# A change to a kernel

A Trainium2 kernel in raw Bass. Each change is traced through the code before it is run; then its result is given, and at the end why.

## The inputs

From the reference program:

~~~python
kernel_name = 'mk_vit_tower_d2_tok_img1024_r4_1f72a9'
~~~

The reference program's inputs, by name, type and shape:

~~~text
x: float32 [64, 3, 168, 168]
L0_tok_pixel_masks: float32 [4, 1, 168, 168]
L0_tok_conv_w: float32 [256, 3, 14, 14]
L0_tok_class_emb: float32 [256]
L0_tok_la_ln_q_g: float32 [256]
L0_tok_la_ln_q_b: float32 [256]
L0_tok_la_wq: float32 [256, 256]
L0_tok_la_ln_kv_g: float32 [256]
L0_tok_la_ln_kv_b: float32 [256]
L0_tok_la_wkv: float32 [256, 512]
L0_tok_la_proj_w: float32 [256, 256]
L0_tok_la_proj_b: float32 [256]
L0_tok_ga_ln_q_g: float32 [256]
L0_tok_ga_ln_q_b: float32 [256]
L0_tok_ga_wq: float32 [256, 256]
L0_tok_ga_ln_kv_g: float32 [256]
L0_tok_ga_ln_kv_b: float32 [256]
L0_tok_ga_wkv: float32 [256, 512]
L0_tok_ga_proj_w: float32 [256, 256]
L0_tok_ga_proj_b: float32 [256]
L0_tok_mod_w: float32 [256, 256]
L0_tok_mod_b: float32 [256]
L0_attn_W_Iq: float32 [128, 256]
L0_attn_W_Ik: float32 [128, 256]
L0_attn_W_Iw: float32 [4, 256]
L0_attn_gate_bias: float32 [4]
L0_attn_head_importance_bias: float32 [16]
L0_attn_W_q: float32 [256, 256]
L0_attn_W_k: float32 [256, 256]
L0_attn_W_v: float32 [256, 256]
L0_attn_W_gv: float32 [256, 256]
L0_attn_W_go: float32 [256, 256]
L0_attn_W_o: float32 [256, 256]
L0_ffn_g1: float32 [256]
L0_ffn_g2: float32 [256]
L0_ffn_Wq: float32 [256, 256]
L0_ffn_Wkc: float32 [64, 256]
L0_ffn_Wvc: float32 [64, 256]
L0_ffn_Wo: float32 [256, 256]
L0_ffn_Wr: float32 [8, 256]
L0_ffn_expert_bias: float32 [8]
L0_ffn_sW1: float32 [256, 256]
L0_ffn_sW2: float32 [256, 256]
L0_ffn_sW3: float32 [256, 256]
L0_ffn_eW1: float32 [8, 256, 256]
L0_ffn_eW2: float32 [8, 256, 256]
L0_ffn_eW3: float32 [8, 256, 256]
L1_attn_W_Q: float32 [8, 256, 32]
L1_attn_W_K: float32 [8, 256, 32]
L1_attn_W_V: float32 [8, 256, 32]
L1_attn_W_G: float32 [256, 256]
L1_attn_W_O: float32 [256, 256]
L1_attn_gn_weight: float32 [256]
L1_attn_gn_bias: float32 [256]
L1_ffn_W1: float32 [1024, 256]
L1_ffn_b1: float32 [1024]
L1_ffn_W2: float32 [256, 1024]
L1_ffn_b2: float32 [256]
~~~

## The kernel

This version passes the check below. Parts that the changes do not touch are left out, as marked.

~~~python
from contextlib import ExitStack
import numpy as np
import concourse.bass as bass
from concourse import mybir
F32 = mybir.dt.float32
ALU = mybir.AluOpType
ACT = mybir.ActivationFunctionType
AX = mybir.AxisListType
P = 128
B = 64
HB = B // 2
T = 17
HW = 16
C = 256
PATCH_K = 588
K_REST = PATCH_K - 4 * P
NJ = 9
ITERS = 8
XC = NJ * P
# ... lines 20 to 27 left out
QC = C // 4
FIXED = T * 256 + T * T * 4 + NJ * C + 2 * T * 16
# ... lines 30 to 39 left out
       ("b1", 8), ("b2", 2)]
VCOL = {}
_n = 0
for _name, _k in VEC:
# ... lines 44 to 50 stand in the diff
    with ctx:
        def sb(name, shape):
            return ctx.enter_context(nc.sbuf_tensor(name, shape, F32))
        sems = {}
        def sem(name):
            if name not in sems:
                sems[name] = ctx.enter_context(nc.semaphore(name))
            return sems[name]
# ... lines 59 to 89 left out
        prodW = take(NJ * C)
        prods = [prodW[:, 0:T * QC], prodW[:, T * QC:2 * T * QC]]
# ... lines 92 to 99 left out
        kv_flat = take(NJ * 2 * KVS)
        kv_raw = kv_flat.rearrange("p (j s n) -> p j s n", j=NJ, s=2)
# ... lines 102 to 113 left out
        sc = take(NJ * 8)
        sm8 = take(8)
        qb8 = take(8)
        st10 = take(10)
# ... lines 118 to 120 left out
        exp_flat = take(9 * 3 * 512)
        w_exp = exp_flat.rearrange("p (e w k n) -> p e w k n", e=9, w=3, k=2)
# ... lines 123 to 126 left out
        w_mqa_flat, w_mo_flat, w_r_flat = take(2 * (C + P + QC)), take(512), take(16)
        w_mqa, w_mo = w2(w_mqa_flat), w2(w_mo_flat)
        w_mq, w_mk, w_mv = w_mqa[:, :, 0:C], w_mqa[:, :, C:C + P], w_mqa[:, :, C + P:C + P + QC]
# ... lines 130 to 135 left out
        w_f1 = exp_flat[:, 0:2048].rearrange("p (k n) -> p k n", k=2)
        w_f2 = exp_flat[:, 2048:4096].rearrange("p (k n) -> p k n", k=8)
        tern = exp_flat[:, 4096:8192]
        w_t1 = tern[:, 0:2048].rearrange("p (k n) -> p k n", k=2)
        w_t2 = tern[:, 2048:4096].rearrange("p (k n) -> p k n", k=8)
        gam = small[:, 400:410]
        hid = qkv_of[0][:, 0:16 * CH].rearrange("p (u k n) -> p u k n", u=2, k=8)
        class Mqa:
            def __init__(self, s):
                at_ = [0]
                def part(n):
                    at_[0] += n
                    return qkv_of[s][:, at_[0] - n:at_[0]]
                self.q = part(2 * NH).rearrange("p (m n) -> p m n", m=2)
                self.k = part(NH)
                self.v_flat = part(8 * QC)
# ... lines 152 to 160 left out
        Y4 = [6, 7, 0, 1]
# ... lines 162 to 168 left out
        NORM_BANKS = {"lnga": X4, "ln0": X4, "ln1": Y4, "rms1": Y4, "rms2": Y4, "ln2": X4, "ln3": X4}
# ... lines 170 to 177 left out
        def _(sp):
# ... lines 179 to 211 left out
            for e in range(9):
                load(w_exp[:, e], a["experts"][:, e], "w_exp_in")
# ... lines 214 to 230 left out
        def _(pe):
# ... lines 232 to 264 left out
            def window_kv(i, drained=()):
                pe.wait_ge(sem("conv_evac"), 6 * i + 6)
                waits(drained)
                for j in range(NJ):
# ... lines 269 to 278 left out
                for j in range(NJ):
# ... lines 280 to 331 left out
            def to_channels(name, s, src, nt, banks, ready, drained=()):
                waits(drained)
                pe.wait_ge(sem(ready), s + 1)
                for g in range((nt + 7) // 8):
                    for t in range(8 * g, min(8 * g + 8, nt)):
                        for r in range(2):
                            last = mm(ps[64 * r:64 * r + 64, banks[g], (t % 8) * QC:(t % 8 + 1) * QC]
                                      .rearrange("p (m b) -> p m b", m=2),
                                      src[:, t, 0:QC], spread[:, r], start=True, stop=True, skip_group_check=True)
# ... lines 341 to 351 left out
            def global_kv(s):
                if s == 0:
# ... lines 354 to 359 left out
                    for q in range(4):
                        for k in range(2):
                            last = mm(ps[32 * q:32 * q + 32, 3, 0:QC], small[:, 16 + 64 * k:16 + 64 * k + 32],
# ... lines 363 to 367 left out
            def class_output(s):
                to_channels("gagg", s, small[:, 272:336].unsqueeze(1), 1, X4, "gatt_done", [("gkv_used", 8 * s + 8)])
# ... lines 370 to 383 left out
            def att0_channels(s):
                to_channels("att0", s, qkv(s, 256), T, Y4, "att0_done", [("win_done", ITERS), ("moe_used", 4 * s)])
            def att0_output(s):
                linear("wo", s, w_o, oT, CH, Y4, lambda c: [("att0_gated", 2 * s + c + 1)], [("att0_used", 3 * s + 3)])
                norm_stats("ln1", s, hT, CH, lambda c: [("wo_used", 4 * s + 2 * c + 2)], [("wo_used", 4 * s + 4)])
            def mqa_scores(s):
                t_ = mqa_of[s]
                linear("mq", s, w_mq, yT, CH, Y4, lambda c: [norm("rms1", s, "out", c + 1)],
                       [norm("ln1", s, "out", 2), ("w_ffn_in", 48)])
                pe.wait_ge(sem("mq_used"), 4 * s + 3)
                for c in range(2):
                    for k in range(2):
                        last = mm(ps[:, Y4[c], 0:CH], w_mk[:, k, :], yT[:, k, cols(s, c)],
                                  start=(k == 0), stop=(k == 1))
                    last.then_inc(sem("mk_ready"), 1)
                for g in range(8):
                    for k in range(2):
                        for j in range(4):
                            last = mm(ps[32 * j:32 * j + T, Y4[2], g * QC:(g + 1) * QC],
# ... lines 403 to 406 left out
                for i in range(HB):
                    for h in range(4):
                        r = 64 * (h % 2)
                        last = mm(ps[32 * h:32 * h + T, Y4[i // 16], (i % 16) * T:(i % 16 + 1) * T],
# ... lines 411 to 414 left out
            def mqa_weigh(s):
# ... lines 416 to 419 left out
                for g in range(8):
                    last = nc.tensor.transpose(ps[:, Y4[2 + g // 4], (g % 4) * P:(g % 4 + 1) * P],
# ... lines 422 to 425 left out
                for g in range(8):
                    for j in range(4):
                        w_ = t_.pT[32 * j:32 * j + T, g, :].rearrange("p (m r t) -> p r m t", m=2, r=2)
                        for r in range(2):
                            last = mm(ps[64 * r:64 * r + 64, Y4[j], 2 * T * g:2 * T * (g + 1)]
# ... lines 431 to 435 left out
            def att1_output(s):
                linear("mo", s, w_mo, oT, CH, Y4, lambda c: [("att1_used", 4 * s + 4)])
                norm_stats("rms2", s, xT, CH, lambda c: [("mo_used", 4 * s + 2 * c + 2)], [("mo_used", 4 * s + 4)])
            def router(s):
                after(pe, *norm("rms2", s, "out", 2))
                for t in range(5):
                    n = min(P, NH - t * P)
                    for k in range(2):
                        c0 = s * NH + t * P
                        last = mm(ps[0:n, Y4[0], t * NEXP:(t + 1) * NEXP], yT[:, k, c0:c0 + n], w_r[:, k, :],
                                  start=(k == 0), stop=(k == 1))
                last.then_inc(sem("logits_ready"), 1)
            def combine(s):
                pe.wait_ge(sem("combine_done"), s + 1)
                cw = small[:, 0:40].rearrange("p (t e) -> p t e", t=5)
                for t in range(5):
                    n = min(P, NH - t * P)
                    last = nc.tensor.transpose(ps[0:NEXP, Y4[1 + t // 4], (t % 4) * P:(t % 4) * P + n],
# ... lines 454 to 459 left out
            def experts(s, c, drained=()):
                base = 36 * s + 18 * c
                waits(drained)
                after(pe, "moe_used", 4 * s + 2 * c)
                for n in range(18 + 2):
                    if n < 18:
                        e, m = n // 2, n % 2
                        if n >= 2:
                            pe.wait_ge(sem("eh_ready"), base + n - 1)
                        for w in range(2):
                            for k in range(2):
                                last = mm(ps[:, 2 + 2 * (n % 2) + w, 0:CH], w_exp[:, e, w, k, m * P:(m + 1) * P],
                                          yT[:, k, cols(s, c)], start=(k == 0), stop=(k == 1))
                            if w == 0 and m == 0 and e < NEXP:
                                mm(ps[:, 6 + e % 2, 0:CH], sel[:, e * P:(e + 1) * P],
                                   cmbT[:, c * CH:(c + 1) * CH], start=True, stop=True)
                        last.then_inc(sem("eup_ready"), 1)
                    if n >= 2:
                        d = n - 2
                        e, k = d // 2, d % 2
                        pe.wait_ge(sem("eh_ready"), base + d + 1)
                        for m in range(2):
                            last = mm(ps[:, m, 0:CH], w_exp[:, e, 2, k, m * P:(m + 1) * P], eh[d % 3],
                                      start=(d == 0), stop=(d == 17))
                        last.then_inc(sem("edown"), 1)
# ... lines 485 to 488 left out
                          [("w_l1_in", 128), norm("ln2", s, "out", 2)])
            def retention_gate(s):
                linear("g", s, w_l1g, xT, CH, X4, lambda c: [], [("qkv2_used", 9 * s + 9)])
# ... lines 492 to 498 stand in the diff
                       [("att2_used", 3 * s + 3), ("gam_used", 1)])
            def mlp(s):
                pe.wait_ge(sem("tern_done"), 1)
# ... lines 502 to 504 left out
                for c in range(2):
                    k0 = 2 * s + c
                    for f in range(8):
                        after(pe, "hid_done", 8 * k0 + f - 3)
                        for k in range(2):
                            last = mm(ps[:, Y4[f % 4], 0:CH], w_t1[:, k, f * P:(f + 1) * P],
# ... lines 511 to 547 left out
            experts(0, 0)
            experts(0, 1)
# ... lines 550 to 554 left out
            retention_gate(0)
            mqa_weigh(1)
            att1_output(1)
            router(1)
# ... lines 559 to 568 stand in the diff
            att2_output(1)
            mlp(1)
        @block.scalar
        def _(act):
# ... lines 573 to 576 left out
            def window_rstd(i):
                act.wait_ge(sem("var10"), i + 1)
                A(st10, st10, ACT.Ln).then_inc(sem("ln10"), 1)
                act.wait_ge(sem("ln10"), i + 1)
                A(st10, st10, ACT.Exp, scale=-0.5).then_inc(sem("rstd10"), 1)
# ... lines 582 to 584 left out
            def conv_evac(i):
                for g in range(2 * NCG):
                    c, m = g // 2, g % 2
                    pc = slice(c * CONV_N, (c + 1) * CONV_N)
                    act.wait_ge(sem("conv_ready"), 6 * i + g + 1)
                    if g == 0:
                        after(act, "sums_ready", i)
                    A(patch_emb[:, m, pc], ps[:, g % 2, 0:CONV_N], ACT.Copy)
# ... lines 593 to 599 stand in the diff
                for j in range(NJ):
                    act.wait_ge(sem("kv_ready"), 9 * i + j + 1)
                    b = 2 + 2 * (j % 2)
# ... lines 603 to 623 left out
            def images_evac(name, s, dst, n, nt, banks, gate=False):
                for g in range((nt + 1) // 2):
# ... lines 626 to 629 left out
                    if gate:
                        A(to[:, :, 0:3 * QC], src[:, :, 0:3 * QC], ACT.Copy)
                        last = A(to[:, :, 3 * QC:4 * QC], src[:, :, 3 * QC:4 * QC], ACT.Sigmoid)
# ... lines 633 to 635 left out
            def channels_evac(name, s, banks):
                for g in range(3):
                    n = min(8, T - 8 * g)
                    act.wait_ge(sem(name + "_ready"), 3 * s + g + 1)
                    c0 = s * NH + 8 * g * HB
                    A(oT[:, :, c0:c0 + n * HB].rearrange("p m (t b) -> p m t b", t=n),
                      ps[:, banks[g], 0:n * QC].rearrange("p (t m b) -> p m t b", t=n, m=2),
                      ACT.Copy).then_inc(sem(name + "_used"), 1)
# ... lines 644 to 675 left out
            def class_output(s):
                act.wait_ge(sem("gagg_ready"), s + 1)
                A(oT[:, :, s * NH:s * NH + HB], ps[:, 2, 0:QC].rearrange("p (m b) -> p m b", m=2),
# ... lines 679 to 688 left out
            def att_exp(name, s, nh, scale):
                act.wait_ge(sem(name + "_max"), s + 1)
                A(S[:, 0:T * T * nh], S[:, 0:T * T * nh], ACT.Exp, scale=scale).then_inc(sem(name + "_exp"), 1)
            def att0_channels(s):
                channels_evac("att0", s, Y4)
# ... lines 694 to 696 left out
            def mqa_scores(s):
                t_ = mqa_of[s]
                for c in range(2):
                    for m in range(2):
                        act.wait_ge(sem("mq_ready"), 4 * s + 2 * c + m + 1)
                        A(t_.q[:, m, c * CH:(c + 1) * CH], ps[:, Y4[2 * c + m], 0:CH],
                          ACT.Copy).then_inc(sem("mq_used"), 1)
                for c in range(2):
                    act.wait_ge(sem("mk_ready"), 2 * s + c + 1)
                    A(t_.k[:, c * CH:(c + 1) * CH], ps[:, Y4[c], 0:CH], ACT.Copy).then_inc(sem("mk_used"), 1)
                act.wait_ge(sem("mv_ready"), s + 1)
                A(t_.v_flat, ps[:, Y4[2], :], ACT.Copy).then_inc(sem("mv_used"), 1)
            def mqa_exp(s):
                t_ = mqa_of[s]
                act.wait_ge(sem("att1_max"), s + 1)
                A(t_.p3[:, :, 0:T], t_.p3[:, :, 0:T], ACT.Exp, scale=QC ** -0.5).then_inc(sem("att1_exp"), 1)
            def mqa_weigh(s):
                t_ = mqa_of[s]
                for b in range(2):
                    act.wait_ge(sem("mpT_ready"), 2 * s + b + 1)
                    A(t_.pT[:, 4 * b:4 * b + 4, :], ps[:, Y4[2 + b], :].rearrange("p (g n) -> p g n", g=4),
                      ACT.Copy).then_inc(sem("mpT_used"), 1)
                for b in range(4):
                    act.wait_ge(sem("att1_ready"), 4 * s + b + 1)
                    to = oT[:, :, s * NH:(s + 1) * NH].rearrange("p m (t g j) -> p m t g j", g=8, j=4)
                    A(to[:, :, :, :, b],
                      ps[:, Y4[b], 0:8 * 2 * T].rearrange("p (b m t) -> p m t b", b=8, m=2),
# ... lines 724 to 729 left out
                act.wait_ge(sem("rw_max"), s + 1)
                A(small[:, 40:80], small[:, 40:80], ACT.Exp).then_inc(sem("rw_exp"), 1)
            def combine(s):
# ... lines 733 to 746 stand in the diff
                images_evac("qkv2", s, qkv(s, 192), 192, T, X4)
            def retention_gate(s):
                for c in range(2):
# ... lines 750 to 752 left out
            def group_norm(s):
                act.wait_ge(sem("gn_var"), s + 1)
                A(S[:, 0:34], S[:, 0:34], ACT.Ln).then_inc(sem("gn_ln"), 1)
                act.wait_ge(sem("gn_ln"), s + 1)
                A(S[:, 0:34], S[:, 0:34], ACT.Exp, scale=-0.5).then_inc(sem("gn_rstd"), 1)
            def mlp(s):
                norm_act("ln3", s, hT, CH, lambda c: [("l1o_used", 4 * s + 2 * c + 2)])
                for c in range(2):
                    k0 = 2 * s + c
                    for f in range(8):
# ... lines 763 to 765 left out
                        A(hid[:, c, f, :], ps[:, Y4[f % 4], 0:CH], ACT.Relu,
# ... lines 767 to 789 left out
            att_exp("att0", 0, 4, 16 ** -0.5)
# ... lines 791 to 804 left out
            att1_output(0)
            att0_qkv(1)
            ln_exp_table()
# ... lines 808 to 814 stand in the diff
            retention_stats(0)
            att0_output(1)
            retention_qkv(0)
            mqa_scores(1)
            mqa_exp(1)
            mqa_weigh(1)
            att1_output(1)
            router(1)
# ... lines 823 to 833 stand in the diff
            mlp(0)
            group_norm(1)
            channels_evac("att2", 1, Y4)
            mlp(1)
        @block.vector
        def _(dve):
# ... lines 840 to 852 left out
            V.memset(ps[:, Y4[2], :], 0.0)
# ... lines 854 to 878 left out
            sc3 = sc.rearrange("p (j h) -> p j h", j=NJ)
            def window_sums(i):
# ... lines 881 to 883 left out
                link(V.tensor_reduce(red_sq, patch_emb.rearrange("p m (j n) -> p m n j", j=NJ), AX.X, ALU.add))
                link(V.tensor_scalar(red, red_sq, 1.0 / NJ, None, ALU.mult))
                V.tensor_copy(yT[:, :, s * NH + r * P:s * NH + (r + 1) * P], red)
# ... lines 887 to 893 stand in the diff
                V.tensor_copy(mean10[:, 0:NJ], kv_raw[:, :, 0, C])
                link(V.tensor_copy(mean10[:, NJ:NJ + 1], st[:, C:C + 1]))
                link(V.tensor_tensor(mean10, mean10, mean10, ALU.mult))
                link(V.tensor_tensor(st10, st[:, 300:310], mean10, ALU.subtract))
                V.tensor_scalar(st10, st10, 0.0, EPS_LN, ALU.max, ALU.add).then_inc(sem("var10"), 1)
                dve.wait_ge(sem("rstd10"), i + 1)
                link(V.scalar_tensor_tensor(out=q_win, in0=st[:, 0:C], scalar=st10[:, NJ:NJ + 1],
                                            in1=bias_row[:, 2 * C:3 * C], op0=ALU.mult, op1=ALU.add))
                prod3 = prodW.rearrange("p (j n) -> p j n", j=NJ)
                V.tensor_tensor(qk_tmp, q_win, bias_row[:, 0:C], ALU.mult)
                link(V.tensor_tensor(prod3, kv_raw[:, :, 0, 0:C],
                                     q_win.unsqueeze(1).to_broadcast([P, NJ, C]), ALU.mult))
                V.tensor_reduce(qb8, qk_tmp.rearrange("p (h d) -> p h d", h=8), AX.X, ALU.add)
                link(V.tensor_reduce(sc, prodW.rearrange("p (a d) -> p a d", d=32), AX.X, ALU.add))
                r9 = st10[:, 0:NJ].unsqueeze(2).to_broadcast([P, NJ, 8])
                link(V.tensor_tensor(sc3, sc3, r9, ALU.mult))
                link(V.tensor_tensor(sc3, sc3, qb8.unsqueeze(1).to_broadcast([P, NJ, 8]), ALU.add))
# ... lines 911 to 916 stand in the diff
                link(V.tensor_tensor(sc3, sc3, qb8.unsqueeze(1).to_broadcast([P, NJ, 8]), ALU.mult))
                link(V.tensor_tensor(sc3, sc3, r9, ALU.mult))
                link(V.tensor_tensor(prodW.rearrange("p (j h d) -> p j h d", j=NJ, h=8),
                                     kv_raw[:, :, 1, 0:C].rearrange("p j (h d) -> p j h d", h=8),
                                     sc3.unsqueeze(3).to_broadcast([P, NJ, 8, 32]), ALU.mult))
                link(V.tensor_reduce(qk_tmp, prodW.rearrange("p (j n) -> p n j", j=NJ), AX.X, ALU.add))
                V.tensor_tensor(aggW[:, i % 4, :], qk_tmp, bias_row[:, C:2 * C], ALU.add).then_inc(sem("win_done"), 1)
                dve.wait_ge(sem("win_done"), i + 1)
            def norm_dve(name, s, src, dst, n, eps, gain=None, drained=()):
# ... lines 926 to 929 left out
                for c in range(2):
# ... lines 931 to 939 left out
                    elif centred:
# ... lines 941 to 945 left out
                        x.append(mark(V.tensor_tensor(
                            dst[:, :, cc], src[:, :, cc],
                            ps[:, banks[2 * c], 0:n].unsqueeze(1).to_broadcast([P, 2, n]), ALU.subtract)))
# ... lines 949 to 952 left out
                for c in range(2):
# ... lines 954 to 956 left out
                    if centred:
                        need(x[c])
                        last = V.tensor_tensor(dst[:, :, cc], dst[:, :, cc],
                                               r.unsqueeze(1).to_broadcast([P, 2, n]), ALU.mult)
# ... lines 961 to 965 left out
            gq = small[:, 144:144 + QC]
            def class_query():
# ... lines 968 to 989 left out
                V.tensor_copy(gq, ps[:, 3, 0:QC]).then_inc(sem("gq_used"), 1)
# ... lines 991 to 1000 left out
            def global_attention(s):
                gkv = qkv(s, 128)[:, 0:HW, :]
                dve.wait_ge(sem("gkv_used"), 8 * s + 8)
                pa = prods[0][:, 0:HW * QC]
# ... lines 1005 to 1007 left out
                link(V.tensor_tensor(pa.rearrange("p (t n) -> p t n", t=HW), gkv[:, :, 0:QC],
                                     gq.unsqueeze(1).to_broadcast([P, HW, QC]), ALU.mult))
                link(V.tensor_reduce(gs, pa.rearrange("p (a d) -> p a d", d=32), AX.X, ALU.add))
                link(V.tensor_reduce(g2, gs.rearrange("p (t h) -> p h t", t=HW), AX.X, ALU.max))
                V.tensor_tensor(gs3, gs3, g2.unsqueeze(1).to_broadcast([P, HW, 2]),
                                ALU.subtract).then_inc(sem("gsc_max"), 1)
                dve.wait_ge(sem("gsc_exp"), s + 1)
                link(V.tensor_reduce(g2, gs.rearrange("p (t h) -> p h t", t=HW), AX.X, ALU.add))
                link(V.reciprocal(gi, g2))
                link(V.tensor_tensor(gs3, gs3, gi.unsqueeze(1).to_broadcast([P, HW, 2]), ALU.mult))
                link(V.tensor_tensor(pa.rearrange("p (t h d) -> p t h d", t=HW, h=2),
                                     gkv[:, :, QC:2 * QC].rearrange("p t (h d) -> p t h d", h=2),
                                     gs3.unsqueeze(3).to_broadcast([P, HW, 2, 32]), ALU.mult))
                V.tensor_reduce(small[:, 272:336], pa.rearrange("p (t n) -> p n t", t=HW), AX.X,
# ... lines 1022 to 1027 left out
            def rotate(x, nh, d, cs, sn):
                xv = x.rearrange("p t (h d) -> p t h d", h=nh)
                pv = prods[0].rearrange("p (t h d) -> p t h d", t=T, h=nh)
                h_ = d // 2
                half = [P, T, nh, h_]
                V.tensor_tensor(pv[:, :, :, 0:h_], xv[:, :, :, h_:d],
                                sn[:, :, 0:h_].unsqueeze(2).to_broadcast(half), ALU.mult)
                link(V.tensor_tensor(pv[:, :, :, h_:d], xv[:, :, :, 0:h_],
# ... lines 1036 to 1043 stand in the diff
                            if t >= 2:
                                need(s_done[t - 2])
                            p_done.append(mark(product(first + t)))
                        if t >= 1:
                            need(p_done[t - 1])
                            s_done.append(mark(reduce(first + t - 1)))
# ... lines 1050 to 1056 stand in the diff
                        prods[t % 2][:, 0:sizes[t] * QC].rearrange("p (k c) -> p k c", c=QC), k_[:, 0:sizes[t], :],
# ... lines 1058 to 1065 stand in the diff
                        prods[t % 2][:, 0:sizes[t] * QC].rearrange("p (k h d) -> p k h d", h=nh, d=d),
                        v_[:, 0:sizes[t], :].rearrange("p k (h d) -> p k h d", h=nh),
                        S[:, t * T * nh:t * T * nh + sizes[t] * nh].rearrange("p (k h) -> p k h", h=nh)
# ... lines 1069 to 1075 stand in the diff
                link(V.tensor_reduce(mx, S[:, 0:T * T * nh].rearrange("p (t k h) -> p t h k", t=T, k=T),
                                     AX.X, ALU.max))
                V.tensor_tensor(s4, s4, mx.unsqueeze(2).to_broadcast([P, T, T, nh]),
                                ALU.subtract).then_inc(sem(name + "_max"), 1)
            def softmax_scale(name, s, nh):
                s4 = S[:, 0:T * T * nh].rearrange("p (t k h) -> p t k h", t=T, k=T)
                ri = prods[0][:, T * nh:2 * T * nh]
                dve.wait_ge(sem(name + "_exp"), s + 1)
                link(V.tensor_reduce(prods[0][:, 0:T * nh].rearrange("p (t h) -> p t h", t=T),
                                     S[:, 0:T * T * nh].rearrange("p (t k h) -> p t h k", t=T, k=T), AX.X, ALU.add))
                link(V.reciprocal(ri, prods[0][:, 0:T * nh]))
                link(V.tensor_tensor(s4, s4, ri.rearrange("p (t h) -> p t h", t=T).unsqueeze(2)
                                     .to_broadcast([P, T, T, nh]), ALU.mult))
            def att0_scores(s):
                q = qkv(s, 256)
                link(V.memset(S, MASKED))
                dve.wait_ge(sem("tab_in"), 64)
                dve.wait_ge(sem("qkv0_used"), 9 * s + 9)
                link(V.tensor_tensor(q[:, :, 128:192], q[:, :, 128:192], q[:, :, 192:256], ALU.mult))
                rotate(q[:, :, 0:64], 4, 16, rope[:, 0], rope[:, 1])
# ... lines 1096 to 1105 stand in the diff
                for b in range(2):
                    dve.wait_ge(sem("msc_ready"), 2 * s + b + 1)
                    half = slice(16 * b, 16 * b + 16)
                    sc_ = ps[:, Y4[b], 0:16 * T].rearrange("p (i k) -> p i k", k=T)
                    link(V.tensor_reduce(t_.top[:, half], sc_, AX.X, ALU.max))
                    last = V.tensor_tensor(t_.p3[:, half, 0:T], sc_,
                                           t_.top[:, half].unsqueeze(2).to_broadcast([P, 16, T]), ALU.subtract)
                last.then_inc(sem("att1_max"), 1)
                dve.wait_ge(sem("att1_exp"), s + 1)
                link(V.tensor_reduce(t_.top, t_.p3[:, :, 0:T], AX.X, ALU.add))
                link(V.reciprocal(t_.inv, t_.top))
                V.tensor_tensor(t_.p3[:, :, 0:T], t_.p3[:, :, 0:T], t_.inv.unsqueeze(2).to_broadcast([P, HB, T]),
                                ALU.mult).then_inc(sem("msc_done"), 1)
            def att2_scores(s):
                q = qkv(s, 192)
                dve.wait_ge(sem("w_l1_in"), 128)
                dve.wait_ge(sem("qkv2_used"), 9 * s + 9)
                rotate(q[:, :, 0:64], 2, 32, xpos[:, 0], xpos[:, 1])
                yield
                rotate(q[:, :, 64:128], 2, 32, xpos[:, 2], xpos[:, 3])
                yield
                yield from scores(q[:, :, 0:64], q[:, :, 64:128], 2, CAUSAL)
                for t in range(T):
                    w = slice(t * T * 2, t * T * 2 + (t + 1) * 2)
                    last = V.tensor_tensor(S[:, w], S[:, w], decay[:, w], ALU.mult)
                link(last)
            def att2_weigh(s):
                q = qkv(s, 192)
                yield from weigh(q[:, :, 128:192], q[:, :, 0:64], 2, CAUSAL)
            def done(name):
                V.memset(prods[0][:, 0:1], 0.0).then_inc(sem(name + "_done"), 1)
            def run(steps_, n=None):
                for i, _ in enumerate(steps_):
                    if n is not None and i + 1 >= n:
                        return
# ... lines 1141 to 1146 left out
            def add_to_h(name, s, banks):
                for c in range(2):
                    for m in range(2):
                        y = hT[:, m, cols(s, c)]
                        dve.wait_ge(sem(name + "_ready"), 4 * s + 2 * c + m + 1)
                        V.tensor_tensor(y, y, ps[:, banks[2 * c + m], 0:CH], ALU.add).then_inc(sem(name + "_used"), 1)
            def att0_output(s):
                add_to_h("wo", s, Y4)
# ... lines 1155 to 1159 left out
            def att1_output(s):
                for c in range(2):
                    for m in range(2):
                        pb = ps[:, Y4[2 * c + m], 0:CH]
# ... lines 1164 to 1168 left out
            def router(s):
# ... lines 1170 to 1173 left out
                cmpA = prods[0][:, 0:320].rearrange("p (t e j) -> p t e j", t=5, e=8)
                cmpB = prods[0][:, 320:640].rearrange("p (t e j) -> p t e j", t=5, e=8)
                rank = prods[0][:, 640:680].rearrange("p (t e) -> p t e", t=5)
# ... lines 1177 to 1179 left out
                V.tensor_copy(small[0:32, 0:40], ps[0:32, Y4[0], 0:40])
                V.tensor_copy(small[32:64, 0:32], ps[32:64, Y4[0], 0:32])
                link(V.tensor_copy(small[64:128, 0:32], ps[64:128, Y4[0], 0:32]))
                link(V.tensor_tensor(rw3, rw3, ebias[:, :].unsqueeze(1).to_broadcast(s58), ALU.add))
                link(V.tensor_reduce(top, rw3, AX.X, ALU.max))
                V.tensor_tensor(rw3, rw3, top.unsqueeze(2).to_broadcast(s58), ALU.subtract).then_inc(sem("lg_max"), 1)
                dve.wait_ge(sem("lg_exp"), s + 1)
                link(V.tensor_reduce(top, rw3, AX.X, ALU.add))
                link(V.reciprocal(inv, top))
                link(V.tensor_tensor(rw3, rw3, inv.unsqueeze(2).to_broadcast(s58), ALU.mult))
                V.tensor_tensor(cmpA, rw3.unsqueeze(2).to_broadcast(s588), rw3.unsqueeze(3).to_broadcast(s588),
                                ALU.is_gt)
                link(V.tensor_tensor(cmpB, rw3.unsqueeze(2).to_broadcast(s588), rw3.unsqueeze(3).to_broadcast(s588),
                                     ALU.is_equal))
                low = lower[:, :].rearrange("p (e j) -> p e j", e=8).unsqueeze(1).to_broadcast(s588)
                link(V.tensor_tensor(cmpB, cmpB, low, ALU.mult))
                link(V.tensor_tensor(cmpA, cmpA, cmpB, ALU.add))
                link(V.tensor_reduce(rank, cmpA, AX.X, ALU.add))
                link(V.tensor_scalar(rank, rank, 2.0, None, ALU.is_lt))
                link(V.tensor_reduce(top, rw3, AX.X, ALU.max))
                V.tensor_tensor(w3, rw3, top.unsqueeze(2).to_broadcast(s58), ALU.subtract).then_inc(sem("rw_max"), 1)
                dve.wait_ge(sem("rw_exp"), s + 1)
                link(V.tensor_tensor(w3, w3, rank, ALU.mult))
                link(V.tensor_reduce(top, w3, AX.X, ALU.add))
                link(V.reciprocal(inv, top))
                V.tensor_tensor(rw3, w3, inv.unsqueeze(2).to_broadcast(s58), ALU.mult).then_inc(sem("combine_done"), 1)
                dve.wait_ge(sem("combine_done"), s + 1)
            def experts(s, c, between):
                base = 36 * s + 18 * c
                for n in range(18):
                    e = n // 2
                    up = ps[:, 3 + 2 * (n % 2), 0:CH]
                    dve.wait_ge(sem("esil_ready"), base + n + 1)
                    after(dve, "edown", base + n - 2)
                    if e < NEXP:
                        link(V.tensor_tensor(emul[n % 2], esil[n % 2], up, ALU.mult))
                        V.tensor_tensor(eh[n % 3], emul[n % 2], ps[:, 6 + e % 2, 0:CH],
                                        ALU.mult).then_inc(sem("eh_ready"), 1)
                    else:
                        V.tensor_tensor(eh[n % 3], esil[n % 2], up, ALU.mult).then_inc(sem("eh_ready"), 1)
                    between(n)
                dve.wait_ge(sem("edown"), base + 18)
# ... lines 1222 to 1228 stand in the diff
                gm = S[:, 100:134].rearrange("p (t h) -> p t h", t=T)
                gv = S[:, 0:34].rearrange("p (t h) -> p t h", t=T)
                p4 = prods[0].rearrange("p (t h d) -> p t h d", t=T, h=2)
# ... lines 1232 to 1240 stand in the diff
            def att2_gated(s):
                for c in range(2):
                    dve.wait_ge(sem("att2_used"), 3 * s + min(3, ((c + 1) * CH - 1) // 256 + 1))
                    dve.wait_ge(sem("g_used"), 4 * s + 4)
                    for m in range(2):
                        y = oT[:, m, cols(s, c)]
                        last = V.tensor_scalar(y, y, v("gn_weight", m), v("gn_bias", m), ALU.mult, ALU.add)
# ... lines 1248 to 1266 stand in the diff
                    last = V.scalar_tensor_tensor(out=t_, in0=raw, scalar=gam[:, 4 + w:5 + w], in1=t_,
                                                  op0=ALU.is_gt, op1=ALU.subtract)
                last.then_inc(sem("tern_done"), 1)
            def final(s, c, m):
                y = hT[:, m, cols(s, c)]
                dve.wait_ge(sem("fc2_ready"), 4 * s + 2 * c + m + 1)
                V.scalar_tensor_tensor(out=y, in0=ps[:, X4[2 * c + m], 0:CH], scalar=v("b2", m), in1=y,
# ... lines 1274 to 1302 stand in the diff
            norm_dve("lnga", 1, yT, xT, LC, EPS_LN, drained=[("proj_ready", 8)])
            att0_output(0)
            global_attention(1)
            mqa_softmax(0)
            class_token(1)
            norm_dve("ln0", 1, hT, xT, CH, EPS_LN, drained=[("gkv_ready", 16)])
            att1_output(0)
# ... lines 1310 to 1318 stand in the diff
            att0_gated(1)
            att0_output(1)
# ... lines 1321 to 1338 stand in the diff
            run(att_w, 8)
            final(0, 0, 0)
            final(0, 0, 1)
# ... lines 1342 to 1348 stand in the diff
            for c in range(2):
                for m in range(2):
                    final(1, c, m)
# ... lines 1352 to 1358 left out
def shape_tables():
# ... lines 1360 to 1373 left out
    gammas = 1.0 - np.exp(np.linspace(np.log(1 / 32.0), np.log(1 / 512.0), 8)).astype(f)
    expo = (np.arange(T)[:, None] - np.arange(T)[None, :]).astype(f)
    d = np.where(expo[None] >= 0, np.exp(expo[None] * np.log(gammas)[:, None, None]), 0.0)
# ... lines 1377 to 1382 left out
def lay_out(i):
# ... lines 1384 to 1415 left out
    a["experts"] = np.stack(ex, 1).reshape(P, 9, 3, 2, C)
# ... lines 1417 to 1420 left out
def kernel(**inputs):
    import concourse.bacc as _bacc
    from concourse.bass_utils import run_bass_kernel_spmd as _run
# ... lines 1424 to 1431 left out
~~~

## The check

Each version is built for the chip and then run in the instruction-level simulator with its race detector on. The run must end, and the outputs must be finite and agree with the reference within bounds. A version can fail by a data race, a semaphore race, a deadlock, NaN or inf, wrong values, a read of memory that it has not written, or a refusal by the build. The simulator fills memory that was never written with NaN and refuses most reads of bytes that still belong to an earlier tile.

## Change 1, to the kernel above

~~~diff
--- before.py
+++ after.py
@@ -44,7 +44,7 @@
     VCOL[_name] = _n
     _n += _k
 NVEC = _n
-CUT_SCORES, CUT_WEIGH = 8, 12
+CUT_SCORES, CUT_WEIGH = (7, 11), (3, 12)
 CAUSAL = [t + 1 for t in range(T)]
 def build(nc, a, out):
     ctx = ExitStack()
@@ -492,7 +492,7 @@
             def att2_channels(s):
                 to_channels("att2", s, qkv(s, 192), T, Y4, "att2_done", [("moe_used", 8)])
                 if s == 0:
-                    pe.wait_ge(sem("gam_sum"), 1)
+                    pe.wait_ge(sem("gam_sum"), 2)
                     mm(ps[:, Y4[3], 0:2], avg[:, :], gam[:, 0:2], start=True, stop=True).then_inc(sem("gam_ready"), 1)
             def att2_output(s):
                 linear("l1o", s, w_l1o, oT, CH, Y4, lambda c: [("att2_gated", 2 * s + c + 1)],
@@ -559,10 +559,10 @@
             combine(1)
             experts(1, 0)
             experts(1, 1)
+            att2_channels(0)
             retention_stats(1)
-            att2_channels(0)
+            att2_output(0)
             retention_qkv(1)
-            att2_output(0)
             retention_gate(1)
             mlp(0)
             att2_channels(1)
@@ -593,7 +593,7 @@
                     A(patch_sq[:, m, pc], ps[:, g % 2, 0:CONV_N], ACT.Square).then_inc(sem("conv_evac"), 1)
                     if g == 0 and i > 0:
                         window_rstd(i - 1)
-                    if g == 3 and i > 0:
+                    if g == 2 and i > 0:
                         window_exp(i - 1)
             def kv_evac(i):
                 after(act, "win_done", i)
@@ -733,14 +733,14 @@
                 act.wait_ge(sem("cmb_ready"), s + 1)
                 A(cmbT[:, 0:512], ps[0:NEXP, Y4[1], :], ACT.Copy)
                 A(cmbT[:, 512:NH], ps[0:NEXP, Y4[2], 0:NH - 512], ACT.Copy).then_inc(sem("cmb_used"), 1)
-            def experts(s, c, exp_at=None, exp=None):
+            def experts(s, c, at_=None, other=None):
                 base = 36 * s + 18 * c
                 for n in range(18):
                     act.wait_ge(sem("eup_ready"), base + n + 1)
                     after(act, "eh_ready", base + n - 1)
                     A(esil[n % 2], ps[:, 2 + 2 * (n % 2), 0:CH], ACT.Silu).then_inc(sem("esil_ready"), 1)
-                    if n == exp_at:
-                        exp()
+                    if n == at_:
+                        other()
             def retention_stats(s):
                 norm_act("ln2", s, hT, CH, lambda c: [("moe_used", 4 * s + 2 * c + 2)])
             def retention_qkv(s):
@@ -808,7 +808,7 @@
             router(0)
             att0_gate(1)
             combine(0)
-            experts(0, 0, 17, lambda: att_exp("att0", 1, 4, 16 ** -0.5))
+            experts(0, 0, 16, lambda: att_exp("att0", 1, 4, 16 ** -0.5))
             experts(0, 1)
             ln_exp_table()
             att0_channels(1)
@@ -823,11 +823,10 @@
             combine(1)
             retention_gate(0)
             experts(1, 0)
-            experts(1, 1)
+            experts(1, 1, 14, lambda: group_norm(0))
             ln_exp_table()
-            group_norm(0)
+            channels_evac("att2", 0, Y4)
             retention_stats(1)
-            channels_evac("att2", 0, Y4)
             retention_qkv(1)
             retention_gate(1)
             ln_exp_table()
@@ -887,7 +886,7 @@
                 link(V.tensor_tensor(red_sq, red, red, ALU.mult))
                 link(V.tensor_tensor(rsq_sum, red_sq[:, 0, :], red_sq[:, 1, :], ALU.add))
                 V.tensor_tensor(sq_sum, patch_sq[:, 0, :], patch_sq[:, 1, :], ALU.add).then_inc(sem("sums_ready"), 1)
-            def window_attention(i):
+            def window_scores(i):
                 dve.wait_ge(sem("stat_ready"), i + 1)
                 dve.wait_ge(sem("kv_evac"), 9 * i + 9)
                 st = ps[:, 6 + i % 2, :]
@@ -911,6 +910,8 @@
                 link(V.tensor_reduce(sm8, sc.rearrange("p (j h) -> p h j", j=NJ), AX.X, ALU.max))
                 V.tensor_tensor(sc3, sc3, sm8.unsqueeze(1).to_broadcast([P, NJ, 8]),
                                 ALU.subtract).then_inc(sem("sc_max"), 1)
+            def window_output(i):
+                r9 = st10[:, 0:NJ].unsqueeze(2).to_broadcast([P, NJ, 8])
                 dve.wait_ge(sem("sc_exp"), i + 1)
                 link(V.tensor_reduce(sm8, sc.rearrange("p (j h) -> p h j", j=NJ), AX.X, ALU.add))
                 link(V.reciprocal(qb8, sm8))
@@ -1036,8 +1037,8 @@
                                      sn[:, :, h_:d].unsqueeze(2).to_broadcast(half), ALU.mult))
                 link(V.tensor_tensor(xv, xv, cs.unsqueeze(2).to_broadcast([P, T, nh, d]), ALU.mult))
                 link(V.tensor_tensor(xv, xv, pv, ALU.add))
-            def weighted(product, reduce, cut):
-                for first, end in ((0, cut), (cut, T)):
+            def weighted(product, reduce, cuts):
+                for first, end in zip((0, *cuts), (*cuts, T)):
                     p_done, s_done = [], []
                     for t in range(end - first + 1):
                         if t < end - first:
@@ -1050,7 +1051,7 @@
                             if t == end - first:
                                 need(s_done[-1])
                             yield
-            def scores(q, k_, nh, sizes, cut=T):
+            def scores(q, k_, nh, sizes, cuts=()):
                 d = QC // nh
                 return weighted(
                     lambda t: V.tensor_tensor(
@@ -1058,8 +1059,8 @@
                         q[:, t, :].unsqueeze(1).to_broadcast([P, sizes[t], QC]), ALU.mult),
                     lambda t: V.tensor_reduce(
                         S[:, t * T * nh:t * T * nh + sizes[t] * nh],
-                        prods[t % 2][:, 0:sizes[t] * QC].rearrange("p (a d) -> p a d", d=d), AX.X, ALU.add), cut)
-            def weigh(v_, o_, nh, sizes, cut=T):
+                        prods[t % 2][:, 0:sizes[t] * QC].rearrange("p (a d) -> p a d", d=d), AX.X, ALU.add), cuts)
+            def weigh(v_, o_, nh, sizes, cuts=()):
                 d = QC // nh
                 return weighted(
                     lambda t: V.tensor_tensor(
@@ -1069,7 +1070,7 @@
                         .unsqueeze(3).to_broadcast([P, sizes[t], nh, d]), ALU.mult),
                     lambda t: V.tensor_reduce(
                         o_[:, t, :], prods[t % 2][:, 0:sizes[t] * QC].rearrange("p (k c) -> p c k", c=QC),
-                        AX.X, ALU.add), cut)
+                        AX.X, ALU.add), cuts)
             def softmax_shift(name, nh):
                 s4 = S[:, 0:T * T * nh].rearrange("p (t k h) -> p t k h", t=T, k=T)
                 mx = prods[0][:, 0:T * nh].rearrange("p (t h) -> p t h", t=T)
@@ -1096,10 +1097,10 @@
                 yield
                 rotate(q[:, :, 64:128], 4, 16, rope[:, 0], rope[:, 1])
                 yield
-                yield from scores(q[:, :, 0:64], q[:, :, 64:128], 4, CAUSAL, cut=CUT_SCORES)
+                yield from scores(q[:, :, 0:64], q[:, :, 64:128], 4, CAUSAL, cuts=CUT_SCORES)
             def att0_weigh(s):
                 q = qkv(s, 256)
-                yield from weigh(q[:, :, 128:192], q[:, :, 0:64], 4, CAUSAL, cut=CUT_WEIGH)
+                yield from weigh(q[:, :, 128:192], q[:, :, 0:64], 4, CAUSAL, cuts=CUT_WEIGH)
             def mqa_softmax(s):
                 t_ = mqa_of[s]
                 link(V.memset(t_.p, 0.0))
@@ -1222,7 +1223,7 @@
                 for m in range(2):
                     y = hT[:, m, cols(s, c)]
                     V.tensor_tensor(y, y, ps[:, m, 0:CH], ALU.add).then_inc(sem("moe_used"), 1)
-            def att2_out(s):
+            def att2_norm(s):
                 q = qkv(s, 192)
                 y4 = q[:, :, 0:64].rearrange("p t (h d) -> p t h d", h=2)
                 shape = [P, T, 2, 32]
@@ -1232,9 +1233,11 @@
                 link(V.tensor_reduce(gm, y4, AX.X, ALU.add))
                 link(V.tensor_scalar(gm, gm, 1.0 / 32, None, ALU.mult))
                 link(V.tensor_tensor(y4, y4, gm.unsqueeze(3).to_broadcast(shape), ALU.subtract))
+                yield
                 link(V.tensor_tensor(p4, y4, y4, ALU.mult))
                 link(V.tensor_reduce(gv, p4, AX.X, ALU.add))
                 V.tensor_scalar(S[:, 0:34], S[:, 0:34], 1.0 / 32, EPS_LN, ALU.mult, ALU.add).then_inc(sem("gn_var"), 1)
+                yield
                 dve.wait_ge(sem("gn_rstd"), s + 1)
                 V.tensor_tensor(y4, y4, gv.unsqueeze(3).to_broadcast(shape), ALU.mult).then_inc(sem("att2_done"), 1)
                 dve.wait_ge(sem("att2_done"), s + 1)
@@ -1248,19 +1251,18 @@
                     link(last)
                     V.tensor_tensor(oT[:, :, cols(s, c)], oT[:, :, cols(s, c)], yT[:, :, cols(s, c)],
                                     ALU.mult).then_inc(sem("att2_gated"), 1)
-            def ternary_mean():
+            def ternary_mean(w):
                 dve.wait_ge(sem("w_f_in"), 32)
-                for w in range(2):
-                    last = V.tensor_reduce(gam[:, w:w + 1], exp_flat[:, 2048 * w:2048 * (w + 1)], AX.X, ALU.add,
-                                           apply_absolute_value=True)
-                last.then_inc(sem("gam_sum"), 1)
-            def ternary_weights():
+                V.tensor_reduce(gam[:, w:w + 1], exp_flat[:, 2048 * w:2048 * (w + 1)], AX.X, ALU.add,
+                                apply_absolute_value=True).then_inc(sem("gam_sum"), 1)
+            def ternary_thresholds():
                 dve.wait_ge(sem("gam_ready"), 1)
                 V.tensor_scalar(gam[:, 2:4], ps[:, Y4[3], 0:2], 1.0 / 1024, EPS_LN, ALU.mult,
                                 ALU.add).then_inc(sem("gam_used"), 1)
                 dve.wait_ge(sem("gam_used"), 1)
                 link(V.tensor_scalar(gam[:, 4:6], gam[:, 2:4], 0.5, None, ALU.mult))
                 link(V.tensor_scalar(gam[:, 6:8], gam[:, 2:4], -0.5, None, ALU.mult))
+            def ternary_weights():
                 for w in range(2):
                     raw, t_ = exp_flat[:, 2048 * w:2048 * (w + 1)], tern[:, 2048 * w:2048 * (w + 1)]
                     link(V.tensor_scalar(t_, raw, gam[:, 6 + w:7 + w], None, ALU.is_lt))
@@ -1274,29 +1276,35 @@
                                        op0=ALU.add, op1=ALU.add).then_inc(sem("final"), 1)
             for i in range(4):
                 window_sums(i)
-                window_attention(i)
+                window_scores(i)
+                window_output(i)
             window_sums(4)
             local_out(0)
             norm_dve("lnga", 0, yT, xT, LC, EPS_LN, drained=[("proj_ready", 4)])
             class_query()
             global_attention(0)
-            window_attention(4)
+            window_scores(4)
+            window_output(4)
             window_sums(5)
             class_token(0)
             norm_dve("ln0", 0, hT, xT, CH, EPS_LN, drained=[("gkv_ready", 8)])
-            att = att0_scores(0)
-            run(att, 2 + CUT_SCORES)
-            window_attention(5)
+            att, att_w = att0_scores(0), att0_weigh(0)
+            run(att, 2 + CUT_SCORES[0])
+            window_scores(5)
+            run(att, CUT_SCORES[1] - CUT_SCORES[0])
+            window_output(5)
             window_sums(6)
             run(att)
             softmax_shift("att0", 4)
-            window_attention(6)
+            window_scores(6)
+            softmax_scale("att0", 0, 4)
+            run(att_w, CUT_WEIGH[0])
+            window_output(6)
             window_sums(7)
-            softmax_scale("att0", 0, 4)
-            att = att0_weigh(0)
-            run(att, CUT_WEIGH)
-            window_attention(7)
-            run(att)
+            run(att_w, CUT_WEIGH[1] - CUT_WEIGH[0])
+            window_scores(7)
+            window_output(7)
+            run(att_w)
             done("att0")
             local_out(1)
             att0_gated(0)
@@ -1310,9 +1318,16 @@
             router(0)
             att = att0_scores(1)
             att_w = att0_weigh(1)
-            experts(0, 0, lambda n: run(att, 1 if n < 17 else None))
-            softmax_shift("att0", 4)
-            experts(0, 1, lambda n: softmax_scale("att0", 1, 4) if n == 0 else run(att_w, 1))
+            def between(n):
+                if n < 16:
+                    run(att, 2 if 2 <= n < 5 else 1)
+                elif n == 16:
+                    run(att)
+                    softmax_shift("att0", 4)
+                else:
+                    softmax_scale("att0", 1, 4)
+            experts(0, 0, between)
+            experts(0, 1, lambda n: run(att_w, 2 if n < 3 else 1))
             run(att_w)
             done("att0")
             norm_dve("ln2", 0, hT, xT, CH, EPS_LN)
@@ -1321,18 +1336,28 @@
             mqa_softmax(1)
             att1_output(1)
             router(1)
-            att = att2_scores(0)
-            experts(1, 0, lambda n: run(att, 2))
-            run(att)
-            att_w = att2_weigh(0)
-            experts(1, 1, lambda n: run(att_w, 1))
-            run(att_w)
-            att2_out(0)
+            att, att_w, att_n = att2_scores(0), att2_weigh(0), att2_norm(0)
+            def between(n):
+                if n < 16:
+                    run(att, 2 if 2 <= n < 5 else 1)
+                else:
+                    run(att)
+                    run(att_w, 2)
+            experts(1, 0, between)
+            def between(n):
+                if n < 12:
+                    run(att_w, 2 if n < 1 else 1)
+                elif n < 15:
+                    run(att_w)
+                    run(att_n, 1)
+                elif n > 15:
+                    ternary_mean(n - 16)
+            experts(1, 1, between)
+            att2_gated(0)
+            ternary_thresholds()
             norm_dve("ln2", 1, hT, xT, CH, EPS_LN)
-            ternary_mean()
-            att2_gated(0)
+            add_to_h("l1o", 0, Y4)
             ternary_weights()
-            add_to_h("l1o", 0, Y4)
             norm_dve("ln3", 0, hT, xT, CH, EPS_LN)
             run(att2_scores(1))
             att_w = att2_weigh(1)
@@ -1342,7 +1367,7 @@
             run(att_w)
             final(0, 1, 0)
             final(0, 1, 1)
-            att2_out(1)
+            run(att2_norm(1))
             att2_gated(1)
             add_to_h("l1o", 1, Y4)
             norm_dve("ln3", 1, hT, xT, CH, EPS_LN)
~~~

### Trace

1. Hunks in order.
- Constants: `CUT_SCORES, CUT_WEIGH` become (7, 11) and (3, 12).
- PE `att2_channels`: `gam_sum` wait goes from 1 to 2.
- PE tail: `att2_channels(0)` goes before `retention_stats(1)`, and `att2_output(0)` before `retention_qkv(1)`.
- ACT `conv_evac`: `window_exp(i - 1)` at g == 2, not 3.
- ACT `experts`: callback renamed; `att_exp("att0", 1)` at n = 16, `group_norm(0)` inside `experts(1, 1)` at n = 14, `channels_evac("att2", 0)` before `retention_stats(1)`.
- DVE: window attention split into scores and output; `weighted` takes several cuts (`prods`, `S`); `att2_norm` is a generator (`S`, `prods[0]`); the ternary step is split in three (`gam`, `exp_flat`, bank 1); the schedule is reinterleaved.

2. `weighted` with cuts. `zip((0, 7, 11), (7, 11, 17))` gives segments 0-7, 7-11, 11-17. In a segment, trip t issues product first+t, then reduce first+t-1, then yields. The last trip issues no product and does `need(s_done[-1])`. So at a cut no product waits in `prods`. Segment 7-11 starts in `prods[1]`, then `prods[0]`; reuse waits on `need(s_done[t - 2])`. With `cuts=()` there is one segment 0-17. There are 17 yields in every case.

3. Do the pauses land on cuts? `prodW` and `prods` are the same bytes, so a pause off a cut would let a window destroy a live product. `run(att, 2 + 7)` returns on yield 9: two rotations plus reduces 0-6, a cut. `run(att, 4)` returns after reduce 10, a cut. For `att_w`, 3 and then 9 yields give 3 and 12, both cuts. All pauses around windows fall on drained points.

4. What crosses from `window_scores` to `window_output`? `sc`, `st10` and `kv_raw`. Both `sm8` and `qb8` are rewritten in output, as are `prodW` and `qk_tmp`. `r9` is redefined in the new function. For i = 5 the intervening code writes `prods` and `S`; for i = 6, also the att0 output columns. `kv_raw` is held because `kv_evac(i)` does `after(act, "win_done", i)` and `win_done` rises only in output. `st10` is rewritten by `window_rstd` only after the next `var10`. The printed allocations give `sc`, `sm8`, `qb8`, `st10` their own `take`.

5. Can `window_exp` at g == 2 wait for something later? It needs `sc_max` = i from `window_scores(i - 1)`, which needs `rstd10`, issued at g == 0 just before. DVE then needs nothing from groups 3-5 of `conv_evac(i)`. No cycle there.

6. Window 6 has a new dependence: `softmax_scale("att0", 0, 4)` waits for `att0_exp` 1 before `window_output(6)`. ACT's `att_exp("att0", 0, ...)` waits for `att0_max`, which DVE raised before `window_scores(6)`. If ACT issues it after `conv_evac(6)` and before `kv_evac(7)`, all moves. If it came after `kv_evac(7)`, that call's wait for `win_done` 7 would form a cycle. The surrounding ACT lines are left out, so this stays open and no failure follows from printed lines.

7. `experts(0, 0)`. Steps given to `att`: n = 0, 1 give 2; n = 2-4 give 6; n = 5-15 give 11; total 19 = 2 + 17. At n = 16 DVE finishes and raises `att0_max` 2. ACT published `esil_ready` for n = 16 before calling `att_exp`, so DVE gets through n = 16 and ACT then gets its maximum. DVE at n = 17 needs Silu 17, issued after `att_exp`, and then `softmax_scale` finds `att0_exp` 2. In `experts(0, 1)`, 6 + 15 = 21 steps cover 17 yields. No stall.

8. `experts(1, 0)` and `(1, 1)`. `att2_scores(0)` uses 19 yields by n = 15; n = 16 runs the decay and its `link(last)` before weighing starts. `att_w` takes 2 + 2, then 2 at n = 0 and 1 for n = 1-11: 17. At n = 12 it is exhausted, and its last reduce was waited for by `need(s_done[-1])`, so `att2_norm` may overwrite `S` and `prods[0]`.

9. Group norm handshake. DVE raises `gn_var` in `between(13)`. ACT calls `group_norm(0)` after publishing Silu 14. DVE at n = 14 has that Silu, publishes its `eh`, then waits for `gn_rstd` 1, which ACT gives after Ln and Exp. Silu 15 needs only the eh of n = 13 and earlier. Both directions are satisfied. An Ln and an Exp between Silus call for table switches; the Trainium skill's page on activation LUTs says the back end places a load before every activation that needs one, so the values stay right.

10. `ternary_mean(0)` at n = 16, `(1)` at n = 17. Does `w_f_in` 32 arrive by then? `w_f1` and `w_f2` fill `exp_flat` columns 0-4095; one expert is 1536 columns, so these bytes are experts 0-2. Their last PE read is down product d = 5, when `edown` is 60. A load gated there would be in time; a load gated on `edown` 72 would need eh of n = 17 while DVE sits at n = 16, a cycle. SP's gate for that load is left out, so neither can be claimed.

11. `gam_sum`. Each call increments once, on DVE, so PE's wait for 2 covers both columns. The matmul writes bank Y4[3] = 1; `att2_channels` waits for `moe_used` 8, which follows DVE's adds from banks 0 and 1. `ternary_thresholds` reads bank 1 after `gam_ready`, and `l1o` waits for `gam_used` 1 before reusing it. The `gam` thresholds are linked before `ternary_weights`; `tern` is overwritten after `gam_ready`, later than the last expert matmul.

12. New tail orders. PE: channels 0, `gam`, ln2 stats 1, l1o 0, qkv 1, gate 1, mlp 0. ACT: channel evacuation 0, ln2 1, qkv 1, gate 1, mlp 0. DVE: gated 0, thresholds, ln2 1, l1o adds, ternary weights, ln3. Gated needs `att2_used` from ACT's first item. ln2 needs PE's second, reached after `gam_ready`. l1o needs gated and `gam_used`, both earlier on DVE. mlp's `tern_done` precedes ln3 on DVE. Banks: att2 uses 6, 7, 0, 1 and ln2 uses X4, which `class_output` shows to hold bank 2; `l1o` waits for `att2_used` 3. These orders agree.

13. `run(att2_norm(1))` drains all three parts, in the old place. The `between` closures run at once, before rebinding.

14. Weighing. No printed line fails. The riskiest new access is the early read of `exp_flat` at n = 16, covered by `dve.wait_ge(sem("w_f_in"), 32)`; its only danger is the unseen load gate, with the ACT position of `att_exp` second. Either would appear as a deadlock. Cuts, step counts and handshakes all fit one another, so a pass is forecast.

Verdict before the run: it passes the check (chance of passing: 76 in 100).

### Result

The version passed the check.

## Why change 1 passed

A near version deadlocked:

~~~text
DeadlockException: Deadlock detected!
simulate(): machine quiescent with 28 timeline(s) still parked — deadlock:
  core 0 I-165: parked on SemWait { wait: SyncWait { sync_type: semaphore, id: 118, ant_name: Some("final"), wait_mode: sem_ge_imm, wait_value: Some(2), wait_reg: None }, receive_overhead_ns: 0 }
  core 0 I-3369: parked on SemWait { wait: SyncWait { sync_type: semaphore, id: 192, ant_name: Some("gam_used"), wait_mode: sem_ge_imm, wait_value: Some(1), wait_reg: None }, receive_overhead_ns: 12 }
[cut]
~~~

From that version to this one:

~~~diff
--- before.py
+++ after.py
@@ -1256,5 +1256,5 @@
                 V.tensor_reduce(gam[:, w:w + 1], exp_flat[:, 2048 * w:2048 * (w + 1)], AX.X, ALU.add,
                                 apply_absolute_value=True).then_inc(sem("gam_sum"), 1)
-            def ternary_weights():
+            def ternary_thresholds():
                 dve.wait_ge(sem("gam_ready"), 1)
                 V.tensor_scalar(gam[:, 2:4], ps[:, Y4[3], 0:2], 1.0 / 1024, EPS_LN, ALU.mult,
@@ -1263,4 +1263,5 @@
                 link(V.tensor_scalar(gam[:, 4:6], gam[:, 2:4], 0.5, None, ALU.mult))
                 link(V.tensor_scalar(gam[:, 6:8], gam[:, 2:4], -0.5, None, ALU.mult))
+            def ternary_weights():
                 for w in range(2):
                     raw, t_ = exp_flat[:, 2048 * w:2048 * (w + 1)], tern[:, 2048 * w:2048 * (w + 1)]
@@ -1354,4 +1355,5 @@
             experts(1, 1, between)
             att2_gated(0)
+            ternary_thresholds()
             norm_dve("ln2", 1, hT, xT, CH, EPS_LN)
             add_to_h("l1o", 0, Y4)
~~~

The weakest place is the handshake over bank 1. PE's `att2_channels(0)` puts the column sums there (`Y4[3]` = 1) and increments `gam_ready`. `att2_output` then may not start the `l1o` matmuls before `("gam_used", 1)`. Only DVE increments `gam_used`, in the instruction that reads the bank. DVE must therefore do that read before it waits in `add_to_h("l1o", 0, Y4)` for `l1o_ready`. This version calls `ternary_thresholds()` right after `att2_gated(0)`, ahead of that wait; only the large `tern` pass stays behind it.

In the near version the read and the increment were still inside `ternary_weights`, called after `add_to_h`. DVE waited for `l1o_ready`, PE for `gam_used`. The message shows an instruction parked on `gam_used` at 1 (I-3369, likely PE's wait before `l1o`); I-165, parked on `final` at 2, is likely a downstream waiter. The list is cut, so DVE's own wait is not shown, but the lines that differ fix the cycle.

The kernel before the change called `ternary_weights()` before `add_to_h("l1o", 0, Y4)`, which protected it. The rule comes from the code: an increment that another engine needs must precede, on its own queue, any wait for that engine's answer.

The trace in hindsight. The forecast was right. Steps 11 and 12 decided it: `l1o` waits for `gam_used` 1, and DVE gives it before the `l1o` adds. Step 14 named the unseen gate of the `exp_flat` load as riskiest, whereas the near run broke at `gam_used`. Steps 6 and 10 stayed open on left-out lines: the place of `att_exp("att0", 0, ...)` on ACT and the load gate. The pass settles that neither makes a cycle in the simulator. A run on the chip: not run.

To carry over. When calls on one engine are reordered around a two-way handshake, check that each increment the other engine waits for comes before the wait for that engine's result; if a function holds both the increment and work to be delayed, see on which side of the wait the increment falls.
